# First raw-Bass version of the fused per-sample conditional projection and multi-adapter low-rank layer, with split float32r products and hand-placed semaphores on five engines

A Trainium2 kernel in raw Bass, reviewed for correctness before it was run.

## The reference

~~~python
import numpy as np
import jax
import jax.numpy as jnp
def _softmax(x, axis=-1):
    return jax.nn.softmax(x, axis=axis)
def _gelu(x):
    return jax.nn.gelu(x, approximate=True)
def _silu(x):
    return jax.nn.silu(x)
def _sigmoid(x):
    return jax.nn.sigmoid(x)
def _layernorm(x, axis=-1, eps=1e-05):
    m = jnp.mean(x, axis=axis, keepdims=True)
    v = jnp.var(x, axis=axis, keepdims=True)
    return (x - m) / jnp.sqrt(v + eps)
def _scatter_add(tgt, idx, src, axis=0):
    return tgt.at[idx].add(src)
def _segment_sum(src, seg, n):
    return jax.ops.segment_sum(src, seg, n)
kernel_name = 'mk_cond_resid_d2_seqx_r2_5f345b'
def setup_inputs(seed: int=0):
    np.random.seed(seed)
    _w = jnp.asarray
    def _rec_inputs():
        import jax
        import jax.numpy as jnp
        _rk = jax.random.key(seed)
        x = -7.109e-05 + 0.9999 * jax.random.normal(jax.random.fold_in(_rk, 1), (128, 128, 1024), jnp.float32)
        _lenS = 128 - jax.random.randint(jax.random.fold_in(_rk, 7), (128,), 0, max(1, 128 // 4) + 1, jnp.int32)
        _lenS2 = 128 - jax.random.randint(jax.random.fold_in(_rk, 8), (128,), 0, max(1, 128 // 4) + 1, jnp.int32)
        itok_B_1_198 = jax.random.randint(jax.random.fold_in(_rk, 11), (128,), 1, 199, jnp.int32)
        itok_B_0_6 = jax.random.randint(jax.random.fold_in(_rk, 12), (128,), 0, 7, jnp.int32)
        return (x, itok_B_1_198, itok_B_0_6)
    x, itok_B_1_198, itok_B_0_6 = _rec_inputs()
    def _L0_cond_setup():
        import jax, jax.numpy as jnp
        import numpy as np
        B, C, T = (128, 128, 1024)
        S, D = (200, 128)
        key = jax.random.key(seed)
        k1, k2, k3 = jax.random.split(key, 3)
        x = jax.random.normal(k1, (B, C, T), dtype=jnp.float32)
        conditions = jax.random.randint(k2, (B,), 0, S, dtype=jnp.int64)
        weights = jax.random.normal(k3, (S, C, D), dtype=jnp.float32) / jnp.sqrt(jnp.float32(C))
        return {'x': x, 'conditions': conditions, 'weights': weights}
    _L0_cond_all = _L0_cond_setup()
    _L0_cond_in = {k: v for k, v in _L0_cond_all.items() if k in ('weights',)}
    del _L0_cond_all
    def _L1_cond_setup():
        import jax, jax.numpy as jnp
        import numpy as np
        B, T, D_IN, D_OUT = (16, 1024, 1024, 1024)
        N_ADAPTERS, RANK = (8, 16)
        key = jax.random.key(seed)
        k_x, k_w, k_a, k_b, k_s, k_idx = jax.random.split(key, 6)
        x = jax.random.normal(k_x, (B, T, D_IN), dtype=jnp.float32)
        W = jax.random.normal(k_w, (D_OUT, D_IN), dtype=jnp.float32) * (1.0 / np.sqrt(D_IN))
        A = jax.random.normal(k_a, (N_ADAPTERS, RANK, D_IN), dtype=jnp.float32) * 0.02
        Bm = jax.random.normal(k_b, (N_ADAPTERS, D_OUT, RANK), dtype=jnp.float32) * 0.02
        scalings = jnp.ones((N_ADAPTERS,), dtype=jnp.float32)
        adapter_idx = jax.random.randint(k_idx, (B,), 0, N_ADAPTERS, dtype=jnp.int32)
        return {'x': x, 'W': W, 'A': A, 'Bm': Bm, 'scalings': scalings, 'adapter_idx': adapter_idx}
    _L1_cond_all = _L1_cond_setup()
    _L1_cond_in = {k: v for k, v in _L1_cond_all.items() if k in ('W', 'A', 'Bm', 'scalings')}
    del _L1_cond_all
    return {'x': x, 'itok_B_1_198': itok_B_1_198, 'itok_B_0_6': itok_B_0_6, 'L0_cond_weights': _L0_cond_in['weights'], 'L1_cond_W': _L1_cond_in['W'], 'L1_cond_A': _L1_cond_in['A'], 'L1_cond_Bm': _L1_cond_in['Bm'], 'L1_cond_scalings': _L1_cond_in['scalings']}
def reference(x, itok_B_1_198, itok_B_0_6, L0_cond_weights, L1_cond_W, L1_cond_A, L1_cond_Bm, L1_cond_scalings):
    import jax
    import jax.numpy as jnp
    def _L0_cond_ref(x, conditions, weights):
        import jax, jax.numpy as jnp
        import numpy as np
        B, C, T = (128, 128, 1024)
        S, D = (200, 128)
        w = weights[conditions]
        return jnp.einsum('bct,bcd->bdt', x, w)
    def _L1_cond_ref(x, W, A, Bm, scalings, adapter_idx):
        import jax, jax.numpy as jnp
        import numpy as np
        B, T, D_IN, D_OUT = (16, 1024, 1024, 1024)
        N_ADAPTERS, RANK = (8, 16)
        H = jnp.einsum('btd,od->bto', x, W)
        A_b = A[adapter_idx]
        B_b = Bm[adapter_idx]
        s_b = scalings[adapter_idx]
        xa = jnp.einsum('btd,brd->btr', x, A_b)
        delta = jnp.einsum('btr,bor->bto', xa, B_b)
        delta = jax.lax.stop_gradient(delta * s_b[:, None, None])
        return H + delta
    x = x + _L0_cond_ref(x, itok_B_1_198, L0_cond_weights)
    x = x + _L1_cond_ref(x, L1_cond_W, L1_cond_A, L1_cond_Bm, L1_cond_scalings, itok_B_0_6)
    return x
_drawn_inputs = setup_inputs
def setup_inputs(seed=0):
    import zlib
    import numpy as np
    out = dict(_drawn_inputs(seed))
    spreads = {'L1_cond_scalings': (1.0, 0.2)}
    factors = {}
    for name, (base, spread) in spreads.items():
        noise = np.random.default_rng([zlib.crc32(name.encode()), seed]).standard_normal(out[name].shape)
        drawn = base * np.exp(spread * noise) if base else spread * noise
        out[name] = jnp.asarray(drawn.astype(out[name].dtype))
    for name, factor in factors.items():
        out[name] = (out[name] * factor).astype(out[name].dtype)
    return out
~~~

## The kernel

A first version; none has passed the check yet.

The kernel computes both residual layers for 128 samples in one pass. It folds each residual into its weight by adding the identity. It forms x1 transposed in fp32, then multiplies high and low float32r parts of x1 by high and low parts of the base weight. The sample's adapter A columns sit beside the weight, so the same matmuls also give the rank-16 activations. These are split, transposed and multiplied by a stacked, pre-scaled B, which accumulates into the same PSUM banks one sample later. Two slots let loads, both products, evacuation and stores overlap.

~~~python
from contextlib import ExitStack
import concourse.bass as bass
from concourse import mybir
F32 = mybir.dt.float32
F32R = mybir.dt.float32r
I32 = mybir.dt.int32
ALU = mybir.AluOpType
ACT = mybir.ActivationFunctionType
P = 128
SLOTS = 2
def bass_cond_then_lora(nc: bass.Bass, x, cond, adapter, cond_w, w_t, a_t, b_t, scalings, out):
    B, C, T = x.shape
    n_cond, _, D = cond_w.shape
    O = w_t.shape[1]
    R, NA, _ = b_t.shape
    K = T // P
    HALF = T // 2
    HK = K // 2
    assert C == P and D == P and T == K * P and O == T and R == 16 and NA * R == P and B % 2 == 0
    ROW = R + O + R
    A_COLS = (0, R + O)
    EVEN = ((0, 348), (348, 348), (696, 344))
    ODD = ((R, 348), (R + 348, 348), (R + 696, 344))
    PIECES = (EVEN, ODD)
    STEP = 32
    WST = 4
    def output_piece(slot, j):
        first, width = PIECES[slot][j]
        lo, hi = max(first, R), min(first + width, R + O)
        return lo - first, lo - R, hi - lo
    xa_bank = (0, 2)
    xa_at = tuple(A_COLS[s] - PIECES[s][xa_bank[s]][0] for s in range(2))
    with ExitStack() as ctx:
        def sb(name, shape, dt):
            return ctx.enter_context(nc.sbuf_tensor(name, shape, dt))
        def sem(name):
            return ctx.enter_context(nc.semaphore(name))
        x_sb = [sb(f"x_sb{s}", [P, T], F32) for s in range(SLOTS)]
        wc_sb = [sb(f"wc_sb{s}", [P, D], F32) for s in range(SLOTS)]
        x1t_hi = [sb(f"x1t_hi{s}", [P, T], F32R) for s in range(SLOTS)]
        x1t_lo = [sb(f"x1t_lo{s}", [P, T], F32R) for s in range(SLOTS)]
        out_sb = [sb(f"out_sb{s}", [P, O], F32) for s in range(SLOTS)]
        w_parts = sb("w_parts", [P, 2 * K, ROW], F32R)
        a_parts = sb("a_parts", [P, 2 * K, P], F32R)
        a_raw = sb("a_raw", [P, K, P], F32)
        w_raw = sb("w_raw", [P, WST, O], F32)
        b_raw = sb("b_raw", [P, NA, O], F32)
        b_stack = sb("b_stack", [P, NA, O], F32R)
        scal = sb("scal", [P, NA], F32)
        low_rows = sb("low_rows", [P, 1], F32)
        ident = sb("ident", [P, P], F32)
        ident_r = sb("ident_r", [P, P], F32R)
        xa_parts = sb("xa_parts", [P, P], F32R)
        xa_t = sb("xa_t", [P, P], F32R)
        cond_sb = sb("cond_sb", [1, B], I32)
        adapter_sb = sb("adapter_sb", [1, B], I32)
        acc = [[ctx.enter_context(nc.psum_tensor(f"acc{s}_{j}", [P, 512], F32)) for j in range(3)] for s in range(2)]
        x1_ps = [ctx.enter_context(nc.psum_tensor(f"x1_ps{h}", [P, HALF], F32)) for h in range(2)]
        idx_loaded = sem("idx_loaded")
        x_loaded = [sem(f"x_loaded{s}") for s in range(SLOTS)]
        wc_loaded = [sem(f"wc_loaded{s}") for s in range(SLOTS)]
        stored = [sem(f"stored{s}") for s in range(SLOTS)]
        w_loaded = [sem(f"w_loaded{k}") for k in range(K)]
        a_loaded = sem("a_loaded")
        b_loaded = sem("b_loaded")
        zeros_set = sem("zeros_set")
        low_rows_set = sem("low_rows_set")
        ident_ready = sem("ident_ready")
        ident_r_ready = sem("ident_r_ready")
        b_cleared = sem("b_cleared")
        w_eye_added = sem("w_eye_added")
        w_hi_ready = sem("w_hi_ready")
        w_lo_ready = sem("w_lo_ready")
        a_hi_ready = sem("a_hi_ready")
        a_lo_ready = sem("a_lo_ready")
        b_scaled = sem("b_scaled")
        b_rounded = sem("b_rounded")
        b_ready = sem("b_ready")
        xa_cleared = sem("xa_cleared")
        wc_ready = sem("wc_ready")
        a_slot_ready = sem("a_slot_ready")
        x1_done = sem("x1_done")
        x1_hi_ready = sem("x1_hi_ready")
        x1_lo_ready = sem("x1_lo_ready")
        main_done = sem("main_done")
        xa_hi_ready = sem("xa_hi_ready")
        xa_ready = sem("xa_ready")
        xa_turned = sem("xa_turned")
        xa_t_ready = sem("xa_t_ready")
        delta_done = sem("delta_done")
        out_act_ready = sem("out_act_ready")
        out_dve_ready = sem("out_dve_ready")
        block = ctx.enter_context(nc.Block())
        def is_first(b):
            return isinstance(b, int) and b == 0
        def is_last(b):
            return isinstance(b, int) and b == B - 1
        @block.sync
        def _(sp):
            def load_x(b, slot):
                sp.dma_start(x_sb[slot][:, :], x[bass.ds(b, 1), :, :].rearrange("b c t -> (b c) t")
                             ).then_inc(x_loaded[slot], 16)
            def load_wc(b, slot):
                c = sp.value_load(cond_sb[0:1, bass.ds(b, 1)], min_val=0, max_val=n_cond - 1)
                sp.dma_start(wc_sb[slot][:, :], cond_w[bass.ds(c, 1), :, :].rearrange("s c d -> (s c) d")
                             ).then_inc(wc_loaded[slot], 16)
            sp.dma_start(cond_sb[:, :], cond).then_inc(idx_loaded, 16)
            sp.dma_start(adapter_sb[:, :], adapter).then_inc(idx_loaded, 16)
            load_x(0, 0)
            sp.wait_ge(idx_loaded, 32)
            load_wc(0, 0)
            for k in range(WST):
                sp.dma_start(w_raw[:, k, :], w_t[k * P:(k + 1) * P, :]).then_inc(w_loaded[k], 16)
                if k == 0:
                    sp.dma_start(a_raw[:, :, :], a_t.rearrange("(k p) m -> p k m", p=P)).then_inc(a_loaded, 16)
            for k in range(WST, K):
                sp.wait_ge(w_lo_ready, k - WST + 1)
                sp.dma_start(w_raw[:, k % WST, :], w_t[k * P:(k + 1) * P, :]).then_inc(w_loaded[k], 16)
            load_x(1, 1)
            load_wc(1, 1)
            sp.wait_ge(b_cleared, NA)
            for g in range(P // STEP):
                sp.dma_start(b_raw[g * STEP:g * STEP + R, :, :], b_t).then_inc(b_loaded, 16)
            sp.dma_start(scal[:, :], scalings.to_broadcast([P, NA])).then_inc(b_loaded, 16)
            def store(b, slot):
                sp.wait_ge(out_act_ready, b + 1)
                sp.wait_ge(out_dve_ready, b + 1)
                sp.dma_start(out[bass.ds(b, 1), :, :].rearrange("b c t -> (b c) t"), out_sb[slot][:, :]
                             ).then_inc(stored[slot], 16)
            def step(b, slot):
                if not is_last(b):
                    sp.wait_ge(x1_done, 2 * b + 2)
                    load_x(b + 2, slot)
                    load_wc(b + 2, slot)
                if not is_first(b):
                    store(b - 1, 1 - slot)
            step(0, 0)
            with sp.Fori(0, (B - 4) // 2) as i:
                step(2 * i + 1, 1)
                step(2 * i + 2, 0)
            step(B - 3, 1)
            store(B - 3, 1)
            store(B - 2, 0)
            store(B - 1, 1)
            for s in range(SLOTS):
                sp.wait_ge(stored[s], 16 * (B // 2))
        @block.tensor
        def _(pe):
            def first_product(b, slot, nth):
                pe.wait_ge(x_loaded[slot], 16 * (nth + 1))
                pe.wait_ge(wc_ready, b + 1)
                for h in range(2):
                    for k in range(HK):
                        t0 = (h * HK + k) * P
                        mm = nc.tensor.matmul(x1_ps[h][:, k * P:(k + 1) * P], x_sb[slot][:, t0:t0 + P],
                                              wc_sb[slot][:, :], start=True, stop=True)
                    mm.then_inc(x1_done, 1)
            def second_product(slot, k):
                t = slice(k * P, (k + 1) * P)
                for lhs, part, first in ((x1t_hi, 0, True), (x1t_hi, K, False), (x1t_lo, 0, False)):
                    for j, (c0, width) in enumerate(PIECES[slot]):
                        mm = nc.tensor.matmul(acc[slot][j][:, 0:width], lhs[slot][:, t],
                                              w_parts[:, part + k, c0:c0 + width],
                                              start=(k == 0 and first), stop=False, skip_group_check=True)
                return mm
            def turn_xa(b):
                pe.wait_ge(xa_ready, b + 1)
                nc.tensor.transpose(x1_ps[0][:, 0:P].bitcast(F32R), xa_parts[:, :], ident_r[:, :]
                                    ).then_inc(xa_turned, 1)
            def low_rank_product(b, slot):
                a = pe.value_load(adapter_sb[0:1, bass.ds(b, 1)], min_val=0, max_val=NA - 1)
                pe.wait_ge(xa_t_ready, b + 1)
                for j in range(3):
                    at, o0, width = output_piece(slot, j)
                    rhs = b_stack[:, bass.ds(a, 1), o0:o0 + width].rearrange("p a o -> p (a o)")
                    mm = nc.tensor.matmul(acc[slot][j][:, at:at + width], xa_t[:, :], rhs,
                                          start=False, stop=True, skip_group_check=True)
                mm.then_inc(delta_done, 1)
            def step(b, slot, nth_next):
                pe.wait_ge(a_slot_ready, b + 1)
                if not is_first(b):
                    pe.wait_ge(out_act_ready, b - 1)
                    pe.wait_ge(out_dve_ready, b - 1)
                for k in range(K):
                    if k % HK == 0:
                        pe.wait_ge(x1_hi_ready, 2 * b + k // HK + 1)
                        pe.wait_ge(x1_lo_ready, 2 * b + k // HK + 1)
                    if is_first(b):
                        pe.wait_ge(w_hi_ready, k + 1)
                        pe.wait_ge(w_lo_ready, k + 1)
                    mm = second_product(slot, k)
                    if k == 0 and not is_first(b):
                        turn_xa(b - 1)
                    if k == 2 and not is_first(b):
                        low_rank_product(b - 1, 1 - slot)
                    if k == HK and not is_last(b):
                        first_product(b + 1, 1 - slot, nth_next)
                mm.then_inc(main_done, 1)
            pe.wait_ge(idx_loaded, 32)
            first_product(0, 0, 0)
            pe.wait_ge(ident_r_ready, 1)
            step(0, 0, 0)
            pe.wait_ge(b_ready, NA)
            with pe.Fori(0, (B - 2) // 2) as i:
                step(2 * i + 1, 1, i + 1)
                step(2 * i + 2, 0, i + 1)
            step(B - 1, 1, 0)
            turn_xa(B - 1)
            low_rank_product(B - 1, 1)
        @block.scalar
        def _(act):
            act.wait_ge(ident_ready, 1)
            nc.scalar.copy(ident_r[:, :], ident[:, :]).then_inc(ident_r_ready, 1)
            def x1_high(b, slot):
                for h in range(2):
                    act.wait_ge(x1_done, 2 * b + h + 1)
                    nc.scalar.copy(x1t_hi[slot][:, h * HALF:(h + 1) * HALF], x1_ps[h][:, :]).then_inc(x1_hi_ready, 1)
            def finish(b, slot, nth):
                act.wait_ge(xa_turned, b + 1)
                nc.scalar.copy(xa_t[:, :], x1_ps[0][:, 0:P]).then_inc(xa_t_ready, 1)
                act.wait_ge(delta_done, b + 1)
                if nth is not None:
                    act.wait_ge(stored[slot], 16 * nth)
                for j in range(2):
                    at, o0, width = output_piece(slot, j)
                    cp = nc.scalar.copy(out_sb[slot][:, o0:o0 + width], acc[slot][j][:, at:at + width])
                cp.then_inc(out_act_ready, 1)
            x1_high(0, 0)
            for k in range(K):
                act.wait_ge(w_eye_added, k + 1)
                nc.scalar.copy(w_parts[:, k, R:R + O], w_raw[:, k % WST, :]).then_inc(w_hi_ready, 1)
                if k == 0:
                    act.wait_ge(a_loaded, 16)
                    nc.scalar.copy(a_parts[:, 0:K, :], a_raw[:, :, :]).then_inc(a_hi_ready, 1)
            x1_high(1, 1)
            for a in range(NA):
                act.wait_ge(b_scaled, a + 1)
                nc.scalar.copy(b_stack[:, a, :], b_raw[:, a, :]).then_inc(b_rounded, 1)
            finish(0, 0, None)
            x1_high(2, 0)
            finish(1, 1, None)
            x1_high(3, 1)
            with act.Fori(0, (B - 4) // 2) as i:
                finish(2 * i + 2, 0, i + 1)
                x1_high(2 * i + 4, 0)
                finish(2 * i + 3, 1, i + 1)
                x1_high(2 * i + 5, 1)
            finish(B - 2, 0, B // 2 - 1)
            finish(B - 1, 1, B // 2 - 1)
        @block.vector
        def _(dve):
            nc.vector.memset(xa_parts[:, :].bitcast(F32), 0.0).then_inc(xa_cleared, 1)
            nc.vector.memset(low_rows[:, :], 0.0).then_inc(low_rows_set, 1)
            dve.wait_ge(low_rows_set, 1)
            for g in (1, 3):
                nc.vector.memset(low_rows[g * STEP:(g + 1) * STEP, :], -1.0).then_inc(low_rows_set, 1)
            def x1_low(b, slot):
                for h in range(2):
                    dve.wait_ge(x1_hi_ready, 2 * b + h + 1)
                    part = slice(h * HALF, (h + 1) * HALF)
                    nc.vector.tensor_tensor(x1t_lo[slot][:, part], x1_ps[h][:, :],
                                            x1t_hi[slot][:, part].bitcast(F32), ALU.subtract).then_inc(x1_lo_ready, 1)
            groups = xa_parts[:, :].rearrange("p (v g m) -> p v g m", v=2, g=2)
            def finish(b, slot, nth):
                xa = acc[slot][xa_bank[slot]][:, xa_at[slot]:xa_at[slot] + R]
                dve.wait_ge(main_done, b + 1)
                if not is_first(b):
                    dve.wait_ge(xa_turned, b)
                for g in range(2):
                    hi = nc.vector.tensor_copy(groups[:, 0, g, 0:R], xa)
                hi.then_inc(xa_hi_ready, 1)
                dve.wait_ge(xa_hi_ready, b + 1)
                for g in range(2):
                    lo = nc.vector.tensor_tensor(groups[:, 1, g, 0:R], xa, groups[:, 0, g, 0:R].bitcast(F32),
                                                 ALU.subtract)
                lo.then_inc(xa_ready, 1)
                dve.wait_ge(delta_done, b + 1)
                if nth is not None:
                    dve.wait_ge(stored[slot], 16 * nth)
                at, o0, width = output_piece(slot, 2)
                nc.vector.tensor_copy(out_sb[slot][:, o0:o0 + width], acc[slot][2][:, at:at + width]
                                      ).then_inc(out_dve_ready, 1)
            x1_low(0, 0)
            for k in range(K):
                dve.wait_ge(w_hi_ready, k + 1)
                nc.vector.tensor_tensor(w_parts[:, K + k, R:R + O], w_raw[:, k % WST, :],
                                        w_parts[:, k, R:R + O].bitcast(F32), ALU.subtract).then_inc(w_lo_ready, 1)
                if k == 0:
                    dve.wait_ge(a_hi_ready, 1)
                    nc.vector.tensor_tensor(a_parts[:, K:2 * K, :], a_raw[:, :, :],
                                            a_parts[:, 0:K, :].bitcast(F32), ALU.subtract).then_inc(a_lo_ready, 1)
            x1_low(1, 1)
            dve.wait_ge(low_rows_set, 3)
            for a in range(NA):
                dve.wait_ge(b_rounded, a + 1)
                nc.vector.scalar_tensor_tensor(out=b_stack[:, a, :], in0=b_stack[:, a, :].bitcast(F32),
                                               scalar=low_rows[:, 0:1], in1=b_raw[:, a, :],
                                               op0=ALU.mult, op1=ALU.add).then_inc(b_ready, 1)
            dve.wait_ge(xa_cleared, 1)
            finish(0, 0, None)
            x1_low(2, 0)
            finish(1, 1, None)
            x1_low(3, 1)
            with dve.Fori(0, (B - 4) // 2) as i:
                finish(2 * i + 2, 0, i + 1)
                x1_low(2 * i + 4, 0)
                finish(2 * i + 3, 1, i + 1)
                x1_low(2 * i + 5, 1)
            finish(B - 2, 0, B // 2 - 1)
            finish(B - 1, 1, B // 2 - 1)
        @block.gpsimd
        def _(pool):
            def add_identity(b, slot, nth):
                pool.wait_ge(wc_loaded[slot], 16 * (nth + 1))
                nc.gpsimd.tensor_tensor(wc_sb[slot][:, :], wc_sb[slot][:, :], ident[:, :], ALU.add
                                        ).then_inc(wc_ready, 1)
            def place_adapter(b, slot):
                a = pool.value_load(adapter_sb[0:1, bass.ds(b, 1)], min_val=0, max_val=NA - 1)
                nc.gpsimd.tensor_copy(w_parts[:, :, A_COLS[slot]:A_COLS[slot] + R],
                                      a_parts[:, :, bass.ds(a * R, R)]).then_inc(a_slot_ready, 1)
            nc.gpsimd.memset(ident[:, :], 0.0).then_inc(zeros_set, 1)
            pool.wait_ge(zeros_set, 1)
            nc.gpsimd.affine_select(out=ident[:, :], in_=ident[:, :], compare_op=ALU.not_equal, fill=1.0, base=0,
                                    pattern=[[-1, P]], channel_multiplier=1).then_inc(ident_ready, 1)
            pool.wait_ge(ident_ready, 1)
            add_identity(0, 0, 0)
            for k in range(K):
                pool.wait_ge(w_loaded[k], 16)
                eye = w_raw[:, k % WST, k * P:(k + 1) * P]
                nc.gpsimd.tensor_tensor(eye, eye, ident[:, :], ALU.add).then_inc(w_eye_added, 1)
                if k == 0:
                    pool.wait_ge(idx_loaded, 32)
                    pool.wait_ge(a_lo_ready, 1)
                    place_adapter(0, 0)
                    place_adapter(1, 1)
                nc.gpsimd.memset(b_raw[:, k, :], 0.0).then_inc(b_cleared, 1)
            add_identity(1, 1, 0)
            pool.wait_ge(b_loaded, 16 * (P // STEP + 1))
            for a in range(NA):
                nc.gpsimd.tensor_scalar(b_raw[:, a, :], b_raw[:, a, :], scal[:, a:a + 1], None, ALU.mult
                                        ).then_inc(b_scaled, 1)
            with pool.Fori(0, (B - 2) // 2) as i:
                for slot in range(2):
                    b = 2 * i + slot + 2
                    add_identity(b, slot, i + 1)
                    pool.wait_ge(main_done, b - 1)
                    place_adapter(b, slot)
_INS = ["x", "cond", "adapter", "cond_w", "w_t", "a_t", "b_t", "scalings"]
def kernel(x, itok_B_1_198, itok_B_0_6, L0_cond_weights, L1_cond_W, L1_cond_A, L1_cond_Bm, L1_cond_scalings):
    import numpy as np
    from concourse import bacc
    from concourse.bass_utils import run_bass_kernel_spmd
    n_adapters, rank, d_in = L1_cond_A.shape
    laid_out = {
        "x": np.asarray(x),
        "cond": np.asarray(itok_B_1_198).reshape(1, -1),
        "adapter": np.asarray(itok_B_0_6).reshape(1, -1),
        "cond_w": np.asarray(L0_cond_weights),
        "w_t": np.asarray(L1_cond_W).T,
        "a_t": np.asarray(L1_cond_A).reshape(n_adapters * rank, d_in).T,
        "b_t": np.asarray(L1_cond_Bm).transpose(2, 0, 1),
        "scalings": np.asarray(L1_cond_scalings).reshape(1, -1),
    }
    nc = bacc.Bacc("TRN2", target_bir_lowering=False, num_devices=1)
    arrays, aps = {}, []
    for name in _INS:
        a = np.ascontiguousarray(laid_out[name])
        arrays[name + "_dram"] = a
        aps.append(nc.dram_tensor(name + "_dram", a.shape, mybir.dt.from_np(a.dtype), kind="ExternalInput").ap())
    out = nc.dram_tensor("out_dram", x.shape, F32, kind="ExternalOutput").ap()
    bass_cond_then_lora(nc, *aps, out)
    return run_bass_kernel_spmd(nc, [arrays], core_ids=[0]).results[0]["out_dram"]
~~~

## The check

The check is the build for the chip, then a run in the instruction-level simulator with its race detector on. The run must end, and the outputs must be finite and agree with the reference within bounds. The ways it can end:

A. it passes
B. a data race: two accesses to the same memory (SBUF, PSUM or DRAM) that nothing orders, a PSUM bank conflict among them
C. a semaphore race: a wait that different increments can meet, or an increment or clear that is not ordered with a wait and can change what the wait sees
D. deadlock or hang: instructions wait on each other for ever, whether the build finds the cycle, the simulator stops, or the run times out
E. NaN or inf turns up in an output or on the way
F. wrong values: finite, but they differ from the reference by more than the check allows
G. a read of memory that was never written or still holds another tile's data, or an access out of bounds
H. the build refuses the kernel: no space, an operand or instruction that the hardware rules do not allow, or a check of the builder such as low-precision accumulation
I. the chip stops the program with an error

## The review, before the run

**Space.** The SBUF tensors add up to about 194 KiB per partition, of which `w_parts` takes 66 and `b_raw` and `b_stack` 32 each. The Trainium skill's SBUF page gives about 208 usable. PSUM holds six `acc` banks and two `x1_ps` banks, exactly eight.

**Column layout.** EVEN covers columns 0..1040 and ODD covers 16..1056. `output_piece` gives widths 332+348+344 and 348+348+328, both 1024. `xa_at` is (0, 328), which lies inside the written widths 348 and 344. An even step never reads 1040..1056 and an odd step never reads 0..16. `place_adapter` for the other slot therefore touches disjoint bytes. Its reuse of a slot waits on `main_done, b - 1`, which means step b-2 has ended.

**x1_ps[0], used three ways.**
- `turn_xa(b - 1)` overwrites it in step b only after `x1_hi_ready` and `x1_lo_ready` reach 2b+1, so both readers of half 0 are done.
- ScalarE copies it to `xa_t`, and `low_rank_product` waits for `xa_t_ready, b + 1` at k=2.
- `first_product(b + 1)` rewrites both halves at k=4, after the waits for 2b+2.

**acc banks.** Step b waits for `out_act_ready` and `out_dve_ready` at b-1, so `finish(b-2)` is complete. VectorE's reads of xa precede `low_rank_product` through `xa_ready`, `xa_turned` and `xa_t_ready`. In the evacuation copies of `finish`, ScalarE reads banks 0 and 1 while VectorE reads bank 2, so these copies share no bank.

**Written bits.** Each bank gets `start` once, at k=0 on the first part. The low-rank matmul uses `start=False` over columns already written, so it adds. The PSUM page of the Trainium skill allows a synchronised read in mid-group, which is what reading xa is.

**Shared SBUF buffers.**
- `x1t_hi` and `x1t_lo`: PE's step b-2 reads precede `first_product(b)`, whose `x1_done` gates ScalarE and then VectorE.
- `xa_parts`: the write waits for `xa_turned, b`. The low part waits for `xa_hi_ready, b + 1`. The initial clear is waited for through `xa_cleared`.
- `xa_t`: `low_rank_product(b-1)` precedes `turn_xa(b)` on PE.
- `w_raw`: chunk k≥4 waits for `w_lo_ready, k - WST + 1`.
- `b_raw`: cleared (8), loaded (5×16 = 80), scaled, rounded, then combined, each with its own semaphore.
- `x_sb` and `wc_sb` reload after `x1_done, 2 * b + 2`.

**Counts.** On PE, `nth_next = i + 1` gives a wait of 16(i+2) for samples 2i+2 and 2i+3, which matches. The loops cover 1..126 on PE, 2..125 in `finish`, 4..127 in the x1 split and 2..127 on GpSimd. Stores 0..127 are all issued, and each `stored` ends at 1024. No two DMAs overlap on an `x_loaded`, `wc_loaded` or `stored` semaphore. `idx_loaded` and `b_loaded` are awaited at their full totals.

**Progress.** The startup weight chain does not depend on `second_product`. It needs `first_product(0)`, which needs only sample 0's loads and `add_identity(0, 0, 0)`. `first_product(1)` at k=4 needs `wc_ready` 2, which follows the eight weight chunks. In steady state SP's `store(b-1)` needs PE at k=2 of step b, and that step's inputs are already loaded. No cycle was found.

**Values.** After the transpose the row groups are hi, hi, lo, lo. `low_rows` is 0, -1, 0, -1, so `b_stack` is high, low, high, low, and all four products appear. Unused rows are zero on both sides. Scaling is folded into `b_raw`. Both identities land on the right diagonal. Dropping lo·lo in the main product is negligible.

**Least trusted.** The float32r rules of the builder deserve the most doubt. `nc.vector.memset(xa_parts[:, :].bitcast(F32), 0.0)` clears a float32r operand through an fp32 view. A check that every writer of such an operand rounds would object. The transpose into `x1_ps[0][:, 0:P].bitcast(F32R)` keeps input and output types equal, so it should pass. A second doubt is a race detector that compares strided ranges by bounding box, because `place_adapter` writes inside `w_parts` while PE reads it. By bytes they are disjoint.

Chances: A 66%, B 6%, C 2%, D 4%, E 1%, F 4%, G 2%, H 14%, I 1%.

Forecast: A

## The result

The version passed the check.

## Why

No earlier try and no run with a part left out is shown. The pass establishes that the version holds as a whole. The reasons below come from reading the code.

**x1_ps[0] serves three uses.** In step b, PE first waits for `x1_hi_ready` and `x1_lo_ready` at 2b+1, so both readers of half 0 have finished. At k=0 `turn_xa(b - 1)` overwrites the bank's first 128 columns. At k=2 `low_rank_product` has `pe.wait_ge(xa_t_ready, b + 1)`, which proves ScalarE has copied the transpose out. Only at k=4 does `first_product(b + 1, 1 - slot, nth_next)` rewrite the bank. Had the first product been issued before k=2, it could have destroyed the transpose before the copy.

**The order on ScalarE keeps the pipeline moving.** In PE's step b+1 the order is `low_rank_product(b)` at k=2, then `first_product(b+2)` at k=4. ScalarE runs `finish` for b, then `x1_high` for b+2. With those two swapped, ScalarE would wait on `x1_done` from k=4. PE would meanwhile wait at k=2 on `xa_t_ready`, which the later `finish` supplies, and neither could go on. VectorE uses the same order.

**Accumulator banks are reused every second sample.** Step b waits with `pe.wait_ge(out_act_ready, b - 1)` and the same for `out_dve_ready`, so `finish` of b-2 is over. The step's waits on `x1_hi_ready` and `x1_lo_ready` at 2b+1 are met by work that ScalarE and VectorE issue after `finish` of b-2, so they give the same order as long as each engine completes its work in order; the waits at b-1 state it directly. During evacuation ScalarE reads banks 0 and 1 and VectorE bank 2. VectorE's earlier reads of xa come before the low-rank matmuls through `xa_ready`, `xa_turned` and `xa_t_ready`.

**The sum survives the late addition.** Each `acc` tensor fills one bank, and `start=(k == 0 and first)` is true once per bank and sample. The low-rank matmul uses `start=False` on columns already written. With `start=True` it would have replaced the main product. The four `start=True` products in each `x1_ps` bank are harmless, because each is complete in itself.

**Adapter columns change while PE reads w_parts.** EVEN ends at 696+344 = 1040 and ODD begins at 16, so neither reads the other slot's 16 columns. For its own slot, GpSimd waits for `main_done, b - 1`, meaning steps 0 to b-2 have ended. If both slots had read all 1056 columns, PE could have read columns while they were being rewritten.

**The split values combine correctly.** The transposed groups are hi, hi, lo, lo and `low_rows` is 0, -1, 0, -1. The instruction with `op0=ALU.mult, op1=ALU.add` therefore leaves B high, low, high, low, and all four products appear. A -1 in group 2 in place of group 1 would have paired hi with hi twice and lo with lo twice, and lost both cross terms.

**Counts.** `nth_next` is i+1 for samples 2i+2 and 2i+3, giving a wait of 16(i+2). Each slot has 64 stores and a final wait of 1024. The clears of `b_raw` are counted by K but awaited by NA. Both are 8 here, and no assertion ties them.

**Not settled.** The measured error and its margin are not shown, nor how many mantissa bits float32r keeps in the simulator. Whether dropping low times low in the main product costs anything measurable is not run. That the builder takes the fp32 memset of `xa_parts` follows from the pass; its rule is not shown.

## On a chip

How the chip rounds float32r in the ScalarE copies, the VectorE subtractions and the PE passes is left open, and the accuracy depends on it; nothing shown settles this. Several increments sit only on the last of a run of instructions, as in `mm.then_inc(delta_done, 1)`; for matmuls the Trainium skill's TensorE page states completion in program order, so that form rests on a stated rule.

## The review in hindsight

The forecast was right. The deciding step was following `x1_ps[0]` through its three uses and finding a wait between each pair, together with the `acc` reuse at b-1.

The main doubt, H at 14%, was the fp32 memset of a float32r tensor. The pass removes it for this build. The bounding-box doubt about `place_adapter` is removed as well.

The progress paragraph is thin. "No cycle was found" checks startup and the store, but not the tightest place: ScalarE and VectorE must run `finish` for b ahead of the x1 split for b+2, because PE issues `low_rank_product` at k=2 and `first_product` at k=4. The order in the code is right, but the review did not show it.

Two smaller gaps remain. "Dropping lo·lo in the main product is negligible" comes without a number, and "cleared (8)" does not mention that the loop counts K while the wait counts NA.

## What to carry to other kernels

When one PSUM bank serves several purposes within a step, list its writers in program order and require, between each pair, a wait that proves every reader of the previous content has finished. When the engines run samples ahead of one another, compare the order of work on each consumer with the order in which the producer issues it, since swapping two blocks on one engine can close a cycle. Where a later matmul adds to an open sum, check that, for as long as the sum is open, `start` is set once per bank and 32-partition quadrant and that its columns were already written.
